# A change to a kernel

A Trainium2 kernel in raw Bass. Each change is traced through the code before it is run; then its result is given, and at the end why.

## The inputs

The reference program's inputs, by name, type and shape:

~~~text
x: float32 [4, 1024, 256]
ctx_1024: float32 [4, 154, 256]
g_xattn: float32 [1]
g_ffn: float32 [1]
L0_xattn_wq: float32 [16, 256, 16]
L0_xattn_bq: float32 [16, 16]
L0_xattn_wk: float32 [16, 256, 16]
L0_xattn_bk: float32 [16, 16]
L0_xattn_wv: float32 [16, 256, 16]
L0_xattn_bv: float32 [16, 16]
L0_xattn_wo: float32 [256, 256]
L0_xattn_bo: float32 [256]
L0_ffn_router_w: float32 [256, 16]
L0_ffn_expert_bias: float32 [16]
L0_ffn_shared_w1: float32 [1, 256, 1024]
L0_ffn_shared_w2: float32 [1, 256, 1024]
L0_ffn_shared_w3: float32 [1, 1024, 256]
L0_ffn_routed_w1: float32 [16, 256, 256]
L0_ffn_routed_w2: float32 [16, 256, 256]
L0_ffn_routed_w3: float32 [16, 256, 256]
~~~

## The kernel

This version passes the check below. Parts that the changes do not touch are left out, as marked.

~~~python
from contextlib import ExitStack
import concourse.bass as bass
from concourse import mybir
F32 = mybir.dt.float32
F32R = mybir.dt.float32r
I32 = mybir.dt.int32
U32 = mybir.dt.uint32
ALU = mybir.AluOpType
ACT = mybir.ActivationFunctionType
AX = mybir.AxisListType.X
P = 128
QUAD = 32
# ... lines 13 to 77 left out
    if kind in ("ST", "SA", "SE", "SF"):
        return "S"
    if kind in ("PV", "PV3", "VB"):
# ... lines 81 to 85 left out
    if kind in ("W0", "W1", "Q0", "Q1", "RT"):
        return "M"
    if kind in ("CT", "KB", "N0", "N1", "X0", "XX", "C0", "C1", "MT"):
# ... lines 89 to 93 left out
        for kind, u in step_events(q, chunks, "PE"):
# ... lines 95 to 103 left out
def flamingo_block(nc, x, ctx_in, g_xattn, g_ffn, wq, bq, wk, bk, wv, bv, wo, bo,
# ... lines 105 to 115 left out
    NT, NCH = T // P, T // CH
    GROUPS = H // 4
    ROWS = 3 * QUAD
    HALF = P // 2
    KW = 2 * KP + HALF
# ... lines 121 to 123 left out
    SH = sw1.shape[2]
    HT = SH // P
    assert SQ == 2 * CH and D == 2 * P and P < SK <= P + QUAD and HD == 16 and H == 16
# ... lines 127 to 136 left out
    def over(host, at, name, shape, dt=F32):
        return nc.alloc_sbuf_tensor_at(name, shape, dt, offset=place[host] + 4 * at)
# ... lines 139 to 141 left out
    TILES = (TOPK * T - E) // P + E
    TILES += TILES % 2
    assert TILES % NCH == 0
    slots_x = nc.dram_tensor("slots_x", [TILES * P, D], F32, kind="Internal").ap()
    slot_home = nc.dram_tensor("slot_home", [TILES * P, 2], I32, kind="Internal").ap()
    def after(eng, semaphore, value):
        if not isinstance(value, int) or value > 0:
            eng.wait_ge(semaphore, value)
    def chunk_tiles(q):
        return bass.ds(q * CHUNK_TILES, CHUNK_TILES)
# ... lines 152 to 154 left out
    xn2_rows = nc.dram_tensor("xn2_rows", [P, NT, D], F32, kind="Internal").ap()
    xn2T_cols = nc.dram_tensor("xn2T_cols", [P, KC, T], F32, kind="Internal").ap()
    key_rows = nc.dram_tensor("key_rows", [2, PAIRS, QUAD, B, 2 * KP], F32, kind="Internal").ap()
    value_rows = nc.dram_tensor("value_rows", [B, SK - P, H, HD + 1], F32, kind="Internal").ap()
    query_rows = nc.dram_tensor("query_rows", [NCH, 2, PAIRS, QUAD, CH], F32, kind="Internal").ap()
# ... lines 160 to 163 left out
    ident = sbuf("ident", [P, P])
    gates = sbuf("gates", [P, 2])
    tg = sbuf("tg", [P, 2])
    shared_w = sbuf("shared_w", [P, KC * 2 * SH + HT * D])
    s12 = shared_w[:, 0:KC * 2 * SH].rearrange("p (c u n) -> p c u n", c=KC, u=2)
    s3 = shared_w[:, KC * 2 * SH:].rearrange("p (m d) -> p m d", m=HT)
    with ExitStack() as st:
# ... lines 171 to 175 left out
        s12_hi = over("q_st0", 0, "s12_hi", [P, KC, 2, SH], F32R)
        s3_hi = over("q_st1", 0, "s3_hi", [P, HT, D], F32R)
        s12_lo = over("shared_w", 0, "s12_lo", [P, KC, 2, SH], F32R)
        s3_lo = over("shared_w", KC * 2 * SH, "s3_lo", [P, HT, D], F32R)
        assert place["q_st1"] == place["q_st0"] + 4 * KC * 2 * SH
        q_st.append(over("shared_w", 0, "q_st2", [ROWS + 2, PAIRS, CH], F32R))
        at = PAIRS * CH
        kf = over("shared_w", at, "kf", [P, 2, KP])
        kh, kl = (over("shared_w", at + (2 * n + 1) * 2 * KP, f"k{n}", [P, 2, 2 * KP], F32R) for n in range(2))
        assert at + 5 * 2 * KP <= KC * 2 * SH + HT * D
# ... lines 186 to 194 left out
        v_main = sb("v_main", [P, B, H, QUAD])
# ... lines 196 to 222 left out
        gated = over("no_home", 0, "gated", [P, 4, TOPK, E])
# ... lines 224 to 228 left out
        def bank(q, kind, u=0):
# ... lines 230 to 282 left out
        def keys_of(p):
            first = p * KW
            if p < HALF_PAIRS:
                return first, first + 2 * P, slice(first, first + 2 * SK)
            return first + 2 * RP, first - HALF, slice(first + 2 * (KP - SK), first + 2 * KP)
        def group_pairs(g):
            return g, HALF_PAIRS + g
        with nc.Block() as block:
            @block.sync
            def _(sp):
# ... lines 293 to 296 left out
                def load_x(first, last, done):
                    sp.dma_start(x_chunks[:, first:last], x_t[:, first:last]).then_inc(done, 16)
# ... lines 299 to 305 left out
                def load_keys(b):
# ... lines 307 to 309 left out
                    for part, src in enumerate((0, 1, 0)):
                        sp.dma_start(
                            raw(k_st[b % 2][QUAD * part:QUAD * (part + 1), :]).rearrange(
# ... lines 313 to 325 left out
                def load_queries(e, c):
# ... lines 327 to 330 left out
                    for part, src in enumerate((0, 0, 1)):
                        sp.dma_start(raw(q_st[e % 3][QUAD * part:QUAD * (part + 1), half, :]),
                                     query_rows[e, src, half].rearrange("j r n -> r j n")
                                     ).then_inc(q_loaded[e % 3][c], 16)
                def load_remaining_values(b):
                    after(sp, pv_done, 8 * b)
                    sp.wait_ge(v_stored, 16 * (b + 1))
                    for j in range(4):
                        at = HALF * (j // 2) + 2 * (RP - REM) * (j // 2) + j % 2
                        first = 8 * (j // 2) + j % 2
                        sp.dma_start(v_rem[at:at + 2 * REM - 1:2, :, QUAD * j:QUAD * j + HV],
                                     value_rows[b, :, first:first + 7:2, :]).then_inc(v_loaded, 16)
# ... lines 343 to 354 left out
                def step(q):
                    n, e, r = q + 1, q + 2, q - 1
                    for kind, u in step_events(q, NCH, "SP"):
# ... lines 358 to 382 left out
                        if kind == "ZS":
                            count = TILES // NCH // len(BACK["ZS"])
                            first = q * (TILES // NCH) + u * count
                            part = slice(first, first + count)
# ... lines 387 to 412 left out
            def _(pool):
# ... lines 414 to 419 left out
                def select(ap, pattern, base, mult):
                    const(g.affine_select(out=ap, in_=ap, compare_op=ALU.not_equal, fill=1.0, base=base,
                                          pattern=pattern, channel_multiplier=mult))
                const(g.memset(ident[:], 0.0))
                select(ident[:], [[-1, P]], 0, 1)
# ... lines 425 to 432 left out
                const(g.iota(no_home[:, :, 0], pattern=[[0, TILES]], base=T, channel_multiplier=0))
                const(g.iota(iota_e[:], pattern=[[1, E]], base=0, channel_multiplier=0,
# ... lines 435 to 440 left out
                def route_step(r, u):
# ... lines 442 to 448 left out
                    if u == 8:
                        pool.wait_ge(homes_cleared, 16)
                        last = g.tensor_tensor(gated[:], hot[:, t], score[:].rearrange(
                            "p t (o e) -> p t o e", o=1).to_broadcast([P, 4, TOPK, E]), ALU.mult)
                    if u == 10:
                        last = g.tensor_tensor(gate[:, t, :], gate[:, t, :], tg[:, 1:2].rearrange(
                            "p (t k) -> p t k", t=1).to_broadcast([P, 4, TOPK]), ALU.mult)
# ... lines 456 to 461 left out
                def step(q):
                    n, e, r = q + 1, q + 2, q - 1
                    for kind, u in step_events(q, NCH, "POOL"):
                        if kind == "P1":
# ... lines 466 to 469 left out
                            g.tensor_tensor(nb[:], nm[:], rstd[:], ALU.mult).then_inc(rstd_ready, 1)
                        if kind == "P2":
# ... lines 472 to 475 left out
                            g.tensor_tensor(nb2[:], nm2[:], rstd2[:], ALU.mult).then_inc(rstd2_ready, 1)
# ... lines 477 to 490 left out
            def _(act):
# ... lines 492 to 524 left out
                def high_down_weights():
                    act.wait_ge(st_done, 20 * NCH)
                    for m in range(0, HT, 4):
# ... lines 528 to 605 left out
            def _(dve):
                v = nc.vector
                dve.wait_ge(consts_done, IDENT)
                v.reduce_sum(mask_sum[:], ident[:].rearrange("p (n d) -> p n d", d=HD), AX).then_inc(mask_step, 1)
# ... lines 610 to 612 left out
                def split_keys(b):
# ... lines 614 to 616 left out
                    for i in range(2):
                        last = v.tensor_scalar(by_head[0][:, :, :, i], kf[:], head_mask[:, i:i + 1], None, ALU.mult)
                    last.then_inc(kh_ready, 1)
                    dve.wait_ge(kh_ready, b + 1)
                    for i in range(2):
                        last = v.scalar_tensor_tensor(by_head[1][:, :, :, i], kf[:], head_mask[:, i:i + 1],
                                                      by_head[0][:, :, :, i].bitcast(F32), ALU.mult, ALU.subtract)
# ... lines 624 to 635 left out
                def row(q, t):
                    return x_sb[:, bass.ds(q * CHUNK_TILES + t, 1), :].rearrange("p o d -> p (o d)")
                def moments(q, st_, mv_, ve_, nm_, step_sem, ve_read):
# ... lines 639 to 644 left out
                    v.tensor_scalar(nm_[:], mv_[:, :, 0], -1.0, None, ALU.mult)
# ... lines 646 to 675 left out
                def low_down_weights():
                    for m in range(0, HT, 4):
# ... lines 678 to 680 left out
                def divide(q, g):
# ... lines 682 to 687 left out
                    v.tensor_tensor(
# ... lines 689 to 691 left out
                        ALU.mult).then_inc(ctxn_ready, 1)
                def step(q):
                    n, e, r = q + 1, q + 2, q - 1
                    if q == 0:
                        dve.wait_ge(tg_ready, 1)
                        dve.wait_ge(rest_loaded, N_REST)
                        v.tensor_scalar(bo_sb[:], bo_sb[:], tg[:, 0:1], None, ALU.mult).then_inc(bo_ready, 1)
                    for kind, u in step_events(q, NCH, "DVE"):
# ... lines 700 to 707 left out
                        if kind in ("W0", "W1"):
# ... lines 709 to 712 left out
                            two = x_sb[:, bass.ds(r * CHUNK_TILES + 2 * c, 2), :]
                            v.scalar_tensor_tensor(two, M[:].rearrange("p (t d) -> p t d", t=2), tg[:, 0:1],
                                                   two, ALU.mult, ALU.add).then_inc(att_ready, 1)
# ... lines 716 to 753 left out
            def _(pe):
# ... lines 755 to 789 left out
                def turn_context(b, into):
                    for c in range(KC):
                        turn(into[:, c * SK:c * SK + P], ctx_sb[:, 0, b, c * P:(c + 1) * P], ident[:])
                        last = turn(into[:, c * SK + P:(c + 1) * SK], ctx_sb[0:REM, 1, b, c * P:(c + 1) * P],
                                    ident[0:REM, 0:REM])
# ... lines 795 to 813 left out
                def turn_chunk(into, src, c, done):
                    for t in range(CHUNK_TILES):
                        last = turn(into[:, t * P:(t + 1) * P], src[:, t, c * P:(c + 1) * P], ident[:])
                    last.then_inc(done, 1)
                def weigh_values(q, g):
# ... lines 819 to 823 left out
                    for j in range(4):
                        head = 8 * (j // 2) + 2 * g + j % 2
                        mm(PV[QUAD * j:QUAD * (j + 1), :], v_main[:, b, head, :], probs[:, g % 2, j, :],
# ... lines 827 to 829 left out
                def turn_sums(q, g):
                    pe.wait_ge(oT_ready, 4 * q + g + 1)
                    for t in range(CHUNK_TILES):
                        last = turn(PV[:, t * P:(t + 1) * P], oT[:, t * P:(t + 1) * P], ident[:])
# ... lines 834 to 836 left out
                def step(q):
                    n, e, r = q + 1, q + 2, q - 1
                    for kind, u in step_events(q, NCH, "PE"):
# ... lines 840 to 883 left out
                        if kind == "MT":
                            pe.wait_ge(sa_read, 32 * (n + 1))
                            for t in range(CHUNK_TILES):
                                last = turn(T0[0:H, t * P:(t + 1) * P], mx[:, t].rearrange("p i c -> p (i c)"), ident[:])
# ... lines 888 to 897 left out
                        if kind == "ST":
# ... lines 899 to 904 left out
                            if i < 4:
                                p = group_pairs(g)[i // 2]
                                first = keys_of(p)[0] + i % 2
                                last = mm(into, keys[:, first:first + 2 * P - 1:2], q_st[q % 3][:, p, :],
                                          start=True, stop=True)
                            else:
                                for p in group_pairs(g):
                                    first = keys_of(p)[1]
                                    last = mm(into, keys[:, first:first + P], q_st[q % 3][:, p, :],
# ... lines 914 to 931 left out
    with ExitStack() as st:
        def sb(name, shape, dt=F32):
            return sbuf(name, shape, dt, st)
        def ps(name):
            return st.enter_context(nc.psum_tensor(name, [P, CH], F32))
        TILE_TURNS = 6
        YS = 4
        MAX_TILES = T // P
        NR = RH // P
        x_rows = slots_x
        shared_hi = sb("shared_hi", [P, KC * 2 * SH + HT * D])
        assert place["shared_hi"] == place["q_st0"]
        act_all = sb("act_all", [P, 8, CH])
        w12 = sb("w12", [P, E, KC, 2 * RH])
        w3 = sb("w3", [P, E, NR, D])
        w12_lo = over("w12", 0, "w12_lo", [P, E, KC, 2 * RH], F32R)
        w12_hi = over("shared_w", 0, "w12_hi", [P, E, KC, 2 * RH], F32R)
        assert place["act_all"] + 4 * 8 * CH == place["shared_w"] + 4 * E * KC * 2 * RH
        expert_words = KC * 2 * RH
        up_only = [e for e in range(E) if e * expert_words < KC * 2 * SH
                   or 0 <= e * expert_words - (KC * 2 * SH + HT * D) < KC * 2 * SH]
        split_order = up_only + [e for e in range(E) if e not in up_only]
        LATE = E - 4 * KC * CH // (NR * D)
        assert 2 * LATE >= E
        xT, xT_hi, xT_lo = ([over("w3", LATE * NR * D + (2 * part + i) * KC * CH, f"{name}{i}", [P, KC, CH], dt)
                             for i in range(2)] for name, part, dt in (("xT", 0, F32), ("xT_hi", 1, F32R), ("xT_lo", 0, F32R)))
        act_s, act_hi, act_lo = ([over("act_all", (4 * part + i) * CH, f"{name}{i}", [P, CH], dt) for i in range(4)]
                                 for name, part, dt in (("act_s", 0, F32), ("act_hi", 1, F32R), ("act_lo", 0, F32R)))
        iota_p = sb("iota_p", [P, MAX_TILES])
        iota_t = sb("iota_t", [1, TILES])
        before = sb("before", [P, P])
        ones = sb("ones", [P, P])
        warm = sb("warm", [P, 2])
        home = sb("home", [P, NT], I32)
        N = NT * E
# ... lines 967 to 979 stand in the diff
                          for part, name in enumerate(("xsT_hi", "xsT_lo")))
        hidT = [over("hots", i * D, f"hidT{i}", [P, NR, P]) for i in range(2)]
        assert TOPK * NT * E >= 4 * D and NT * E >= 2 * D and place["ones"] == place["before"] + 4 * P and D == 2 * P
        count_e, pad_e, end_e = sb("count_e", [P, E]), sb("pad_e", [P, E]), sb("end_e", [P, E])
        shift_e = sb("shift_e", [P, E])
# ... lines 985 to 991 stand in the diff
        free_all = over("hid1", 96, "free_all", [E + 1, P])
        left_at = over("hid1", 96 + P, "left_at", [P, E])
        first, last_ = (sb(n, [P, E + 1]) for n in ("first", "last_"))
        from_, to = (sb(n, [E + 1, 1]) for n in ("from_", "to"))
        row_of, nr_p = sb("row_of", [P, 2 * E + 1]), sb("nr_p", [P, E])
        place_nr = over("xs0", 0, "place_nr", [P, P])
        left = over("x_sb", 2 * CHUNK_TILES * D, "left", [P, E, P])
        spare = over("slot_f", 0, "spare", [P, TILES])
        home_f, home_at = over("x_sb", 3 * D, "home_f", [P, TILES]), over("x_sb", 3 * D + TILES, "home_at", [P, TILES], I32)
        idx = [sb(f"idx{i}", [P, CHUNK_TILES, TOPK], I32) for i in range(2)]
        home_now = [sb(f"home_now{i}", [P, CHUNK_TILES, TOPK, 2], I32) for i in range(2)]
        homes = over("x_sb", 0, "homes", [P, TILES, 2], I32)
        tile_homes = sb("tile_homes", [P, YS], I32)
        tile_home = [tile_homes[:, i:i + 1] for i in range(YS)]
        EARLY = 2 * CHUNK_TILES * D // (KC * 2 * RH)
        rows = [w12[:, 0:EARLY].rearrange("p e c n -> p (e c n)").rearrange("p (i t d) -> p i t d", i=2, d=D)[:, i]
                for i in range(2)]
        gates_in = homes[:].bitcast(F32)
        out_rows = out.rearrange("b q d -> (b q) d")
        out_t = out_rows.rearrange("(c p t) d -> p c t d", p=P, t=CHUNK_TILES)
        bank = [ps(f"bank{i}") for i in range(8)]
        w12_loaded, w12_hi_ready = sem("w12_loaded"), sem("w12_hi_ready")
        w12_ready = sem("w12_ready")
        we_loaded = sem("we_loaded")
        iotas_done = sem("iotas_done")
        xT_loaded = [sem(f"xT_loaded{i}") for i in range(2)]
        steps = sem("steps")
        ranks_done, ranks_kept = sem("ranks_done"), sem("ranks_kept")
        slots_ready = sem("slots_ready")
        tiles_ready = sem("tiles_ready")
        xT_hi_ready, xT_ready = sem("xT_hi_ready"), sem("xT_ready")
        h_done, silu_ready, prod_ready = sem("h_done"), sem("silu_ready"), sem("prod_ready")
        act_hi_ready, act_ready = sem("act_hi_ready"), sem("act_ready")
        act_used, y_added = sem("act_used"), sem("y_added")
        rows_loaded = [sem(f"rows_loaded{i}") for i in range(2)]
# ... lines 1027 to 1035 left out
        ys_stored = [sem(f"ys_stored{i}") for i in range(YS)]
# ... lines 1037 to 1041 left out
        def run_tiles(eng, first, last, step, turn=TILE_TURNS):
            turns = (last - first) // turn
            with eng.Fori(0, turns) as j:
                for i in range(turn):
                    step(j * turn + first + i, (first + i) % 4)
            for t in range(first + turns * turn, last):
# ... lines 1048 to 1051 left out
                for i in range(2):
                    step(j * 2 + 1 + i, 1 - i)
            step(NCH - 1, 1)
        with nc.Block() as block:
            @block.sync
            def _(sp):
                for i in range(2):
                    sp.dma_start(xT[i][:], xn2T_cols[:, :, i * CH:(i + 1) * CH]).then_inc(xT_loaded[i], 16)
                for i in range(2):
                    sp.dma_start(rows[i], xn2_rows[:, i * CHUNK_TILES:(i + 1) * CHUNK_TILES, :]
                                 ).then_inc(rows_loaded[i], 16)
                def load_w12(experts):
                    for kc in range(KC):
                        for u, w in enumerate((rw1, rw2)):
                            sp.dma_start(w12[:, experts, kc, u * RH:(u + 1) * RH],
                                         w[experts, kc * P:(kc + 1) * P, :].rearrange("e p n -> p e n")
                                         ).then_inc(w12_loaded, 16)
                def load_w3(experts):
                    for r in range(NR):
                        sp.dma_start(w3[:, experts, r, :],
                                     rw3[experts, r * P:(r + 1) * P, :].rearrange("e p n -> p e n")
                                     ).then_inc(we_loaded, 16)
                load_w12(slice(EARLY, E))
                sp.wait_ge(slots_ready, 1)
                sp.wait_ge(tiles_ready, 1)
                load_w3(slice(0, LATE))
                def store_base(c):
                    sp.wait_ge(y_added, c + 1)
                    sp.dma_start(out_t[:, c], x_chunks[:, c]).then_inc(base_stored, 16)
                for j in range(1, NCH // 2):
                    for i in range(2):
                        c = j * 2 + i
                        sp.wait_ge(h_done, HT * (c - 1))
                        sp.dma_start(xT[i][:], xn2T_cols[:, :, c * CH:(c + 1) * CH]).then_inc(xT_loaded[i], 16)
                        if c >= 3:
                            store_base(c - 3)
# ... lines 1088 to 1099 stand in the diff
                sp.wait_ge(left_marked, 1)
                load_tile(0, 0)
                load_tile(1, 1)
                sp.wait_ge(h_done, NCH * HT)
                load_w3(slice(LATE, E))
                store_base(NCH - 1)
                sp.wait_ge(base_stored, 16 * NCH)
                sp.dma_start(homes[:], slot_home.rearrange("(t p) o -> p t o", p=P), allow_slow_non_contiguous=True
# ... lines 1108 to 1114 stand in the diff
                count = [0]
                def const(ins):
                    ins.then_inc(iotas_done, 1)
                    count[0] += 1
                    pool.wait_ge(iotas_done, count[0])
                fl = dict(allow_small_or_imprecise_dtypes=True)
                const(g.iota(home[:].rearrange("p (c t) -> p c t", t=CHUNK_TILES),
                             pattern=[[CH, NCH], [1, CHUNK_TILES]], base=0, channel_multiplier=CHUNK_TILES))
# ... lines 1123 to 1129 stand in the diff
                const(g.memset(row_of[:], 0.0))
                const(g.iota(row_of[:, E:E + 1], pattern=[[0, 1]], base=0, channel_multiplier=CHUNK_TILES, **fl))
                const(g.memset(ones[:], 1.0))
                const(g.memset(zero_row[:], 0.0))
                const(g.affine_select(out=before[:], in_=ones[:], compare_op=ALU.is_gt, fill=0.0, base=0,
                                      pattern=[[1, P]], channel_multiplier=-1))
                assert count[0] == IOTAS
                pool.wait_ge(slots_ready, 1)
                def place(c, i, j):
                    after(pool, rows_placed[i], j * N_SCATTER)
                    pool.sem_inc(pool_holds, 1)
                    g.tensor_copy(idx[i][:], slot[:, chunk_tiles(c), :]).then_inc(idx_ready, 1)
                    g.tensor_copy(home_now[i][:, :, :, 0], home[:, chunk_tiles(c)].rearrange(
                        "p (t o) -> p t o", o=1).to_broadcast([P, CHUNK_TILES, TOPK])).then_inc(idx_ready, 1)
                    g.tensor_copy(home_now[i][:, :, :, 1].bitcast(F32), gate[:, chunk_tiles(c), :]).then_inc(idx_ready, 1)
                    pool.wait_ge(idx_ready, 3 * c + 3)
                    pool.wait_ge(rows_loaded[i], j * 16 + 16)
                    pool.sem_inc(pool_holds, 1)
                    for t in range(CHUNK_TILES):
                        for k in range(TOPK):
                            at_slot = bass.IndirectOffsetOnAxis(ap=idx[i][:, t, k:k + 1], axis=0)
                            pool.indirect_dma_start(out=x_rows, out_offset=at_slot, in_=rows[i][:, t, :],
                                                    in_offset=None).then_inc(rows_placed[i], 16)
                            pool.indirect_dma_start(out=slot_home, out_offset=at_slot, in_=home_now[i][:, t, k, :],
                                                    in_offset=None).then_inc(rows_placed[i], 16)
                place(0, 0, 0)
                place(1, 1, 0)
                with pool.Fori(1, NCH // 2) as j:
# ... lines 1158 to 1179 stand in the diff
                run_tiles(pool, YS + 2, TILES, store_tile, 2 * YS)
            @block.scalar
            def _(act):
                s = nc.scalar
                s.activation(warm[:], tg[:], ACT.Silu)
                def high_xT(c, i):
                    act.wait_ge(xT_loaded[i], (c - i) * 8 + 16)
                    s.copy(xT_hi[i][:], xT[i][:]).then_inc(xT_hi_ready, 1)
                def keep_ranks():
                    act.wait_ge(ranks_done, 1)
                    s.copy(rank[:], bank[4][:].rearrange("p (t e) -> p t e", e=E)).then_inc(ranks_kept, 1)
                    s.copy(total[:], bank[5][:].rearrange("p (t e) -> p e t", e=E)).then_inc(ranks_kept, 1)
                def shared(c, i):
                    for m in range(HT):
                        n = c * HT + m
                        if m == 0 and isinstance(c, int) and c == 0:
                            high_xT(0, 0)
                            keep_ranks()
                        act.wait_ge(h_done, n + 1)
                        after(act, act_used, n - 3)
                        s.activation(act_s[m % 4][:], bank[m % 2][:], ACT.Silu).then_inc(silu_ready, 1)
                        act.wait_ge(prod_ready, n + 1)
                        s.copy(act_hi[m % 4][:], act_s[m % 4][:]).then_inc(act_hi_ready, 1)
                        if m == 3 and not (isinstance(c, int) and c == NCH - 1):
                            high_xT(c + 1, 1 - i)
                run_chunks(act, shared)
                act.wait_ge(w12_loaded, 16 * 4 * KC)
                act.wait_ge(h_done, NCH * HT)
                for n, e in enumerate(split_order):
                    if n == len(up_only):
                        act.wait_ge(act_used, NCH * HT)
                    s.copy(w12_hi[:, e], w12[:, e]).then_inc(w12_hi_ready, 1)
                def turn_in(t, i):
                    act.wait_ge(xs_turned, t + 1)
                    after(act, up_done, t - 1)
# ... lines 1215 to 1232 left out
            def _(dve):
                v = nc.vector
                done = [0]
                def then(ins):
                    done[0] += 1
                    ins.then_inc(steps, 1)
                    dve.wait_ge(steps, done[0])
                def over_e(ap):
                    return ap.rearrange("p (o e) -> p o e", o=1).to_broadcast([P, NT, E])
                def count_tokens():
                    then(v.tensor_tensor_scan(upto[:].rearrange("p e t -> p (e t)"), total[:].rearrange("p e t -> p (e t)"),
                                              zero_row, 0.0, ALU.add, ALU.add))
                    then(v.tensor_copy(end_e[:], upto[:, :, NT - 1]))
                    then(v.tensor_copy(count_e[:, 0:1], end_e[:, 0:1]))
                    then(v.tensor_tensor(count_e[:, 1:E], end_e[:, 1:E], end_e[:, 0:E - 1], ALU.subtract))
                def count_tiles():
                    cmp = tmp[:].rearrange("p t e -> p (t e)").rearrange("p (e n) -> p e n", e=E)
                    then(v.tensor_tensor(cmp, count_e[:].rearrange("p (e o) -> p e o", o=1).to_broadcast([P, E, MAX_TILES]),
                                         iota_p[:].rearrange("p (o n) -> p o n", o=1).to_broadcast([P, E, MAX_TILES]),
                                         ALU.is_gt))
                    then(v.reduce_sum(pad_e[:], cmp, AX))
                    then(v.tensor_tensor(shift_e[:], count_e[:], end_e[:], ALU.subtract))
                    then(v.tensor_tensor_scan(end_e[:], pad_e[:], zero_row[:, 0:E], 0.0, ALU.add, ALU.add))
                    then(v.tensor_tensor(pad_e[:], end_e[:], pad_e[:], ALU.subtract))
                    then(v.scalar_tensor_tensor(shift_e[:], pad_e[:], float(P), shift_e[:], ALU.mult, ALU.add))
                def place_tokens():
                    then(v.tensor_tensor(upto[:], upto[:], total[:], ALU.subtract))
                    then(v.tensor_tensor(tmp[:], rank[:], upto[:].rearrange("p e t -> p t e"), ALU.add))
                    then(v.tensor_tensor(tmp[:], tmp[:], over_e(shift_e[:]), ALU.add))
                def pick_slots():
                    for k in range(TOPK):
                        then(v.tensor_tensor(total[:].rearrange("p e t -> p (e t)").rearrange("p (t e) -> p t e", e=E),
                                             hot[:, :, k, :], tmp[:], ALU.mult))
                        then(v.reduce_sum(slot_f[:, :, k], total[:].rearrange("p e t -> p (e t)").rearrange(
                            "p (t e) -> p t e", e=E), AX))
                    v.tensor_copy(slot[:], slot_f[:]).then_inc(slots_ready, 1)
                def tiles_experts():
                    then(v.tensor_tensor(tile_cmp[:], end_e[0:1, :].rearrange("p (o e) -> p o e", o=1).to_broadcast(
# ... lines 1271 to 1280 stand in the diff
                    then(v.memset(last_[:], float(TILES)))
                    then(v.tensor_copy(last_[:, 0:E], end_e[:]))
                    for column, ends in ((from_, first), (to, last_)):
                        then(v.tensor_tensor(ends[0:E + 1, :], ends[0:E + 1, :], ident[0:E + 1, 0:E + 1], ALU.mult))
                        then(v.reduce_sum(column[:], ends[0:E + 1, :], AX))
                    then(v.tensor_scalar(span[:], tile_nr[0:E + 1, :], from_[:], None, ALU.is_ge))
                    then(v.scalar_tensor_tensor(span[:], tile_nr[0:E + 1, :], to[:], span[:], ALU.is_lt, ALU.mult))
                def count_left():
                    then(v.tensor_tensor(shift_e[:], end_e[:], pad_e[:], ALU.subtract))
                    then(v.scalar_tensor_tensor(shift_e[:], shift_e[:], -float(P), count_e[:], ALU.mult, ALU.add))
                    then(v.scalar_tensor_tensor(left_at[:], hots[:, 0, :], 8.0 * P, rank[:, 0, :], ALU.mult, ALU.subtract))
                    then(v.scalar_tensor_tensor(left_at[:], count_e[:], float(P), left_at[:], ALU.is_lt, ALU.mult))
                    then(v.scalar_tensor_tensor(left_at[:], left_at[:], float(P), shift_e[:], ALU.add, ALU.add))
                    then(v.memset(odd[:, 0:TILES:2], 0.0))
                    then(v.tensor_scalar(odd[:, 1:TILES:2], tile_nr[:, 1:TILES:2], end_e[:, E - 1:E], None, ALU.is_ge))
                    v.tensor_tensor(left_at[:], left_at[:], nr_p[:], ALU.add).then_inc(tiles_ready, 1)
                def mark_left():
                    dve.wait_ge(tiles_ready, 1)
                    dve.wait_ge(base_stored, 16 * (NCH - 2))
                    v.tensor_tensor(left[:], place_nr[:].rearrange("p (o n) -> p o n", o=1).to_broadcast([P, E, P]),
                                    left_at[:].rearrange("p (e o) -> p e o", o=1).to_broadcast([P, E, P]), ALU.is_equal
                                    ).then_inc(left_marked, 1)
                def keep_free():
                    dve.wait_ge(free_turned, 1)
                    v.tensor_copy(free_all[:], bank[5][0:E + 1, 0:P]).then_inc(free_found, 1)
                def keep_spare():
                    dve.wait_ge(spread, 1)
                    v.scalar_tensor_tensor(spare[:], bank[4][:, 0:TILES], float(-T), odd[:], ALU.add, ALU.add
                                           ).then_inc(spread_kept, 1)
                def find_homes():
                    dve.wait_ge(homes_loaded, 16)
                    dve.wait_ge(spread_kept, 1)
                    then(v.tensor_copy(home_f[:], homes[:, :, 0]))
                    then(v.scalar_tensor_tensor(spare[:], home_f[:], float(T), spare[:], ALU.is_ge, ALU.mult))
                    then(v.tensor_tensor(home_at[:], home_f[:], spare[:], ALU.add))
# ... lines 1316 to 1319 left out
                def shared(c, i):
                    first = isinstance(c, int) and c == 0
                    for m in range(HT):
                        n = c * HT + m
                        if first:
                            if m == 0:
                                low_xT(0, 0)
                        dve.wait_ge(silu_ready, n + 1)
                        v.tensor_tensor(act_s[m % 4][:], act_s[m % 4][:], bank[2 + m % 2][:], ALU.mult
                                        ).then_inc(prod_ready, 1)
                        dve.wait_ge(act_hi_ready, n + 1)
                        v.tensor_tensor(act_lo[m % 4][:], act_s[m % 4][:], act_hi[m % 4][:].bitcast(F32), ALU.subtract
                                        ).then_inc(act_ready, 1)
                        if m == 3 and not (isinstance(c, int) and c == NCH - 1):
                            low_xT(c + 1, 1 - i)
                        if m == 1 and not first:
                            add_outputs(c - 1)
                        if m == 3 and isinstance(c, int) and c == NCH - 1:
                            mark_left()
                        if first:
                            if m == 0:
                                dve.wait_ge(ranks_kept, 2)
                                count_tokens()
                            elif m == 1:
                                count_tiles()
                            elif m == 2:
                                place_tokens()
                            elif m == 4:
                                pick_slots()
                            elif m == 5:
                                tiles_experts()
                                count_left()
                def add_outputs(c):
                    dve.wait_ge(act_used, c * HT + HT)
                    for t in range(CHUNK_TILES):
                        row = x_sb[:, bass.ds(c * CHUNK_TILES + t, 1), :].rearrange("p o d -> p (o d)")
                        last = v.scalar_tensor_tensor(row, bank[4 + t][:, 0:D], tg[:, 1:2], row, ALU.mult, ALU.add)
                    last.then_inc(y_added, 1)
                run_chunks(dve, shared)
# ... lines 1359 to 1367 stand in the diff
                                    ).then_inc(w12_ready, 1)
                def low_xs(t, i):
                    dve.wait_ge(xsT_hi_ready, t + 1)
                    v.tensor_tensor(xsT_lo[i][:], bank[i][:, 0:D].rearrange("p (c k) -> p c k", c=KC),
                                    xsT_hi[i][:].bitcast(F32), ALU.subtract).then_inc(xsT_ready, 1)
                def hidden(t, i):
                    dve.wait_ge(sil_ready, t + 1)
                    v.tensor_tensor(hid[i][:], hid[i][:], bank[2 + i][:, RH:2 * RH], ALU.mult).then_inc(hid_ready, 1)
                def turn_hidden(t, i):
                    dve.wait_ge(hid_turned, t + 1)
                    after(dve, down_done, t - 1)
                    v.tensor_copy(hidT[i][:], bank[4 + i][:, 0:RH].rearrange("p (c k) -> p c k", c=NR)
                                  ).then_inc(hidT_ready, 1)
                def outputs(t, i):
                    dve.wait_ge(down_done, t + 1)
# ... lines 1383 to 1389 stand in the diff
                low_xs(0, 0)
                low_xs(1, 1)
                hidden(0, 0)
                low_xs(2, 0)
                hidden(1, 1)
                turn_hidden(0, 0)
                find_homes()
                low_xs(3, 1)
                hidden(2, 0)
                turn_hidden(1, 1)
                outputs(0, 0)
                low_xs(4, 0)
                hidden(3, 1)
                turn_hidden(2, 0)
                outputs(1, 1)
                def tile_step(t, k):
                    i = k % 2
                    if not isinstance(t, int) or t + 3 < TILES:
                        low_xs(t + 3, 1 - i)
                    hidden(t + 2, i)
                    turn_hidden(t + 1, 1 - i)
                    outputs(t, k)
                for t in range(2, YS):
                    tile_step(t, t)
                run_tiles(dve, YS, TILES - 2, tile_step, 2 * YS)
                turn_hidden(TILES - 1, 1)
                outputs(TILES - 2, YS - 2)
                outputs(TILES - 1, YS - 1)
            @block.tensor
            def _(pe):
                mm, turn = nc.tensor.matmul, nc.tensor.transpose
                pe.wait_ge(iotas_done, IOTAS)
                mm(bank[4][:], before[:], hots[:].rearrange("p t e -> p (t e)"), start=True, stop=True)
                mm(bank[5][:], ones[:], hots[:].rearrange("p t e -> p (t e)"), start=True, stop=True
                   ).then_inc(ranks_done, 1)
                def three_passes(out_, lhs_hi, lhs_lo, rhs_hi, rhs_lo, start, stop):
# ... lines 1426 to 1428 left out
                def shared(c, i):
                    first = isinstance(c, int) and c == 0
                    pe.wait_ge(xT_ready, c + 1)
                    for m in range(HT):
                        n = c * HT + m
# ... lines 1434 to 1440 left out
                        last.then_inc(h_done, 1)
                        if m >= 2:
                            down_shared(c, m - 2)
                        elif not first:
                            down_shared(c - 1, HT - 2 + m)
                def down_shared(c, m):
                    pe.wait_ge(act_ready, c * HT + m + 1)
                    if isinstance(c, int) and c == 0:
# ... lines 1449 to 1452 left out
                    for t in range(CHUNK_TILES):
                        rows_ = slice(t * P, (t + 1) * P)
                        last = three_passes(bank[4 + t][:, 0:D], act_hi[m % 4][:, rows_], act_lo[m % 4][:, rows_],
                                            s3_hi[:, m, :], s3_lo[:, m, :], m == 0, m == HT - 1)
                    last.then_inc(act_used, 1)
                run_chunks(pe, shared)
                down_shared(NCH - 1, HT - 2)
                down_shared(NCH - 1, HT - 1)
                pe.wait_ge(tiles_ready, 1)
                def expert(t):
                    return pe.value_load(tile_e[0:1, bass.ds(t, 1)], min_val=0, max_val=E - 1)
                def turn_in(t, i):
                    pe.wait_ge(xs_loaded[i], (t - i) * 8 + 16)
                    after(pe, xsT_ready, t - 1)
                    for kc in range(KC):
                        last = turn(bank[i][:, kc * P:(kc + 1) * P], xs[i][:, kc * P:(kc + 1) * P], ident[:])
                    last.then_inc(xs_turned, 1)
                def up(t, i, e):
                    pe.wait_ge(xsT_ready, t + 1)
                    after(pe, hid_ready, t - 1)
                    for kc in range(KC):
                        hi, lo = (w[:, bass.ds(e, 1), kc, :].rearrange("p o n -> p (o n)") for w in (w12_hi, w12_lo))
# ... lines 1475 to 1477 left out
                def turn_hidden(t, i):
                    pe.wait_ge(hid_ready, t + 1)
                    after(pe, hidT_ready, t - 1)
                    for r in range(NR):
                        last = turn(bank[4 + i][:, r * P:(r + 1) * P], hid[i][:, r * P:(r + 1) * P], ident[:])
                    last.then_inc(hid_turned, 1)
                def down(t, i, e):
                    pe.wait_ge(hidT_ready, t + 1)
                    after(pe, ys_ready, t - 1)
                    for r in range(NR):
                        last = mm(bank[6 + i][:, 0:D], hidT[i][:, r, :],
                                  w3[:, bass.ds(e, 1), r, :].rearrange("p o n -> p (o n)"),
# ... lines 1490 to 1493 left out
                for e in range(E + 1):
                    last = mm(bank[5][0:E + 1, 0:P], row_of[:, E - e:2 * E + 1 - e], left[:, e, :] if e < E else ident[:],
# ... lines 1496 to 1540 left out
def kernel(**inputs):
# ... lines 1542 to 1547 left out
    for name in _INS:
        a = _np.ascontiguousarray(inputs[name])
        arrays[f"in_{name}_dram"] = a
        args.append(nc.dram_tensor(f"in_{name}_dram", a.shape, _mybir.dt.from_np(a.dtype), kind="ExternalInput").ap())
    shape = inputs["x"].shape
    args.append(nc.dram_tensor("out_dram", shape, _mybir.dt.float32, kind="ExternalOutput").ap())
    flamingo_block(nc, *args)
    return _run(nc, [arrays], core_ids=[0]).results[0]["out_dram"]
~~~

## The check

Each version is built for the chip and then run in the instruction-level simulator with its race detector on. The run must end, and the outputs must be finite and agree with the reference within bounds. A version can fail by a data race, a semaphore race, a deadlock, NaN or inf, wrong values, a read of memory that it has not written, or a refusal by the build. The simulator fills memory that was never written with NaN and refuses most reads of bytes that still belong to an earlier tile.

## Change 1, to the kernel above

~~~diff
--- before.py
+++ after.py
@@ -967,13 +967,14 @@
         scratch = w3[:, 0:LATE].rearrange("p e r d -> p (e r d)")
         assert TILES * E + 5 * N <= LATE * NR * D
         tile_cmp = scratch[0:1, 0:TILES * E].rearrange("p (t e) -> p t e", e=E)
-        inner = scratch[0:1, 0:TILES]
+        alone = scratch[0:1, 0:TILES - 1]
         at = TILES * E
         total, upto = (scratch[:, at + i * N:at + (i + 1) * N].rearrange("p (e t) -> p e t", e=E) for i in range(2))
         zero_row = scratch[:, at + 2 * N:at + 3 * N]
         tmp, rank = (scratch[:, at + i * N:at + (i + 1) * N].rearrange("p (t e) -> p t e", e=E) for i in (3, 4))
         xs = [sb(f"xs{i}", [P, D]) for i in range(2)]
         hid = [sb(f"hid{i}", [P, D]) for i in range(2)]
+        ticks = nc.dram_tensor("ticks", [YS, QUAD], F32, kind="Internal").ap()
         ys = [over("before", 0, "ys0", [P, D]), sb("ys1", [P, D])]
         ys += [over("x_sb", (i + 1) * D, f"ys{2 + i}", [P, D]) for i in range(YS - 2)]
         xsT_hi, xsT_lo = ([over("hot", (2 * part + i) * D, f"{name}{i}", [P, KC, P], F32R) for i in range(2)]
@@ -985,7 +986,7 @@
         slot_f = sb("slot_f", [P, NT, TOPK])
         slot = sb("slot", [P, NT, TOPK], I32)
         tile_f, tile_e = sb("tile_f", [1, TILES]), sb("tile_e", [1, TILES], I32)
-        landed, same = over("hid0", 0, "landed", [1, TILES + YS]), over("hid1", 0, "same", [1, TILES])
+        landed, same = over("hid0", 0, "landed", [1, TILES + YS]), over("hid1", 0, "same", [1, TILES + 1])
         tile_wait = sb("tile_wait", [1, TILES], I32)
         span, tile_nr = (over("hid0", 96 + i * TILES, n, [(E + 1, P)[i], TILES]) for i, n in enumerate(("span", "tile_nr")))
         odd = over("hid1", 0, "odd", [P, TILES])
@@ -1088,12 +1089,13 @@
                     for i in range(2):
                         sp.wait_ge(rows_placed[i], j * N_SCATTER)
                         sp.dma_start(rows[i], xn2_rows[:, chunk_tiles(j * 2 + i), :]).then_inc(rows_loaded[i], 16)
-                for c in range(NCH - 3, NCH - 1):
-                    sp.wait_ge(h_done, HT * (c + 2))
-                    store_base(c)
+                sp.wait_ge(h_done, HT * (NCH - 1))
+                store_base(NCH - 3)
                 for i in range(2):
                     sp.wait_ge(rows_placed[i], NCH // 2 * N_SCATTER)
                 load_w12(slice(0, EARLY))
+                sp.wait_ge(h_done, HT * NCH)
+                store_base(NCH - 2)
                 def load_tile(t, i):
                     after(sp, xs_turned, t - 1)
                     sp.dma_start(xs[i % 2][:], x_rows[bass.ds(t * P, P), :]).then_inc(xs_loaded[i % 2], 16)
@@ -1108,7 +1110,7 @@
                              ).then_inc(homes_loaded, 16)
                 run_tiles(sp, 2, TILES, load_tile)
                 for i in range(YS):
-                    sp.wait_ge(ys_stored[i], 16 * (TILES // YS))
+                    sp.wait_ge(ys_stored[i], 16 * (TILES // YS) + 16)
             @block.gpsimd
             def _(pool):
                 g = nc.gpsimd
@@ -1123,7 +1125,7 @@
                 const(g.iota(iota_p[:], pattern=[[P, MAX_TILES]], base=0, channel_multiplier=0, **fl))
                 const(g.iota(iota_t[:], pattern=[[1, TILES]], base=0, channel_multiplier=0, **fl))
                 const(g.iota(landed[:].rearrange("p (n i) -> p n i", i=YS), pattern=[[16, TILES // YS + 1], [0, YS]],
-                             base=0, channel_multiplier=0, **fl))
+                             base=16, channel_multiplier=0, **fl))
                 const(g.iota(tile_nr[:], pattern=[[1, TILES]], base=0, channel_multiplier=0, **fl))
                 const(g.iota(nr_p[:], pattern=[[0, E]], base=0, channel_multiplier=1, **fl))
                 const(g.iota(place_nr[:], pattern=[[1, P]], base=0, channel_multiplier=0, **fl))
@@ -1158,22 +1160,24 @@
                     for i in range(2):
                         place(j * 2 + i, i, j)
                 def store_tile(t, i):
-                    first = isinstance(t, int) and t < YS + 2
-                    if not first:
-                        prior = pool.value_load(tile_wait[0:1, bass.ds(t, 1)], min_val=16, max_val=16 * (TILES // YS))
+                    if not isinstance(t, int) or t >= 1:
+                        prior = pool.value_load(tile_wait[0:1, bass.ds(t, 1)], min_val=16, max_val=16 * (TILES // YS) + 16)
                     pool.wait_ge(home_ready, t + 1)
                     pool.wait_ge(ys_ready, t + 1)
-                    if first and t >= 1:
-                        pool.wait_ge(ys_stored[(t - 1) % YS], 16 * ((t - 1) // YS + 1))
-                    if not first:
-                        pool.wait_ge(ys_stored[(i - 2) % YS], (t - 2 - (i - 2) % YS) * (16 // YS) + 16)
+                    if not isinstance(t, int) or t >= 2:
+                        pool.wait_ge(ys_stored[(i - 2) % YS], (t - 2 - (i - 2) % YS) * (16 // YS) + 32)
                         pool.sem_inc(pool_holds, 1)
+                    if not isinstance(t, int) or t >= 1:
                         pool.wait_ge(ys_stored[(i - 1) % YS], prior)
                     pool.sem_inc(pool_holds, 1)
                     pool.indirect_dma_start(
                         out=out_rows, out_offset=bass.IndirectOffsetOnAxis(ap=tile_home[i], axis=0),
                         in_=ys[i][:], in_offset=None, compute_op=ALU.add).then_inc(ys_stored[i], 16)
                 pool.wait_ge(tiles_ready, 1)
+                for i in range(YS):
+                    pool.dma_start(ticks[i:i + 1, :], ident[0:1, 0:QUAD]).then_inc(ys_stored[i], 16)
+                for i in range(YS):
+                    pool.wait_ge(ys_stored[i], 16)
                 pool.wait_ge(base_stored, 16 * NCH)
                 for t in range(YS + 2):
                     store_tile(t, t % YS)
@@ -1271,10 +1275,11 @@
                         [1, TILES, E]), iota_t[:].rearrange("p (t o) -> p t o", o=1).to_broadcast([1, TILES, E]), ALU.is_le))
                     then(v.reduce_sum(tile_f[:], tile_cmp[:], AX))
                     then(v.tensor_scalar(tile_e[:], tile_f[:], float(E - 1), None, ALU.min))
+                    then(v.memset(same[:], 0.0))
                     then(v.tensor_tensor(same[:, 1:TILES], tile_f[:, 1:TILES], tile_f[:, 0:TILES - 1], ALU.is_equal))
-                    then(v.memset(inner[:, TILES - 1:TILES], 0.0))
-                    then(v.tensor_tensor(inner[:, 1:TILES - 1], same[:, 1:TILES - 1], same[:, 2:TILES], ALU.mult))
-                    then(v.scalar_tensor_tensor(tile_wait[:, 1:TILES], inner[:, 1:TILES], -16.0, landed[:, YS:YS + TILES - 1],
+                    then(v.tensor_tensor(alone[:], same[:, 0:TILES - 1], same[:, 2:TILES + 1], ALU.max))
+                    then(v.tensor_tensor(alone[:], alone[:], same[:, 1:TILES], ALU.mult))
+                    then(v.scalar_tensor_tensor(tile_wait[:, 1:TILES], alone[:], -16.0, landed[:, YS:YS + TILES - 1],
                                                 ALU.mult, ALU.add))
                     then(v.tensor_copy(first[:, 0:E], pad_e[:]))
                     then(v.tensor_copy(first[:, E:E + 1], end_e[:, E - 1:E]))
@@ -1359,9 +1364,9 @@
                 for n, e in enumerate(split_order):
                     if n == 2:
                         add_outputs(NCH - 1)
-                    if n == 4:
+                    if n == 10:
                         keep_free()
-                    if n == 6:
+                    if n == 13:
                         keep_spare()
                     dve.wait_ge(w12_hi_ready, n + 1)
                     v.tensor_tensor(w12_lo[:, e], w12[:, e], w12_hi[:, e].bitcast(F32), ALU.subtract
@@ -1383,7 +1388,7 @@
                     if isinstance(t, int) and t < YS:
                         pass
                     else:
-                        dve.wait_ge(ys_stored[i], (t - i) * (16 // YS))
+                        dve.wait_ge(ys_stored[i], (t - i) * (16 // YS) + 16)
                     v.tensor_copy(tile_home[i], home_at[:, bass.ds(t, 1)]).then_inc(home_ready, 1)
                     v.tensor_scalar(ys[i][:], bank[6 + i % 2][:, 0:D], gates_in[:, bass.ds(t, 1), 1], None, ALU.mult
                                     ).then_inc(ys_ready, 1)
~~~

### Trace

1. The hunks, in order.
- Scratch: `inner` (`TILES` words) becomes `alone = scratch[0:1, 0:TILES - 1]`. A new DRAM tensor `ticks` is `[YS, QUAD]`.
- `same` over `hid1` grows to `TILES + 1`.
- SP: `store_base(NCH - 2)` moves behind `load_w12(slice(0, EARLY))` and a wait for `h_done` at `HT * NCH`.
- SP end: the `ys_stored` waits gain 16.
- Pool: `landed` starts at 16.
- `store_tile`: guards and thresholds change, and four tick DMAs precede it.
- DVE `tiles_experts`: `same` is cleared, `alone` is computed, and `tile_wait` reads `alone`.
- DVE split loop: `keep_free` and `keep_spare` move to n = 10 and n = 13.
- `outputs`: the `ys_stored` wait gains 16.

2. Sizes. `hots` is viewed as NT*E columns against a PSUM bank of CH columns. With CH = 512 and the printed views, a consistent example is E = 16, NT = 32, T = 4096, TOPK = 2. Then `(8192 - 16) // 128 + 16` = 63 + 16 = 79, rounded up to 80 = TILES, and NCH = 8. The operand question below does not depend on these numbers.

3. `same` at 81 words stays below word 96 of `hid1`, where `free_all` starts. `odd` shares words 0 to 79, but its writers are in `count_left`, called after `tiles_experts` on DVE. Every `then` waits for its own step. `landed` is 84 words, also below 96, where `span` starts in `hid0`. These overlays close.

4. New use of `same`. `v.memset(same[:], 0.0)` clears entries 0..80. The comparison then fills 1..79, so entries 0 and 80 are defined zeros. The first new product is `v.tensor_tensor(alone[:], same[:, 0:TILES - 1], same[:, 2:TILES + 1], ALU.max)`. The inputs span 0..78 and 2..80, 79 elements each, and `alone[:]` has 79. The second multiplies by `same[:, 1:TILES]`, entries 1..79, again 79. The widths agree. `alone` lies over the start of `tile_cmp`, whose reader, the `reduce_sum`, completed earlier through `then`. The storage is free.

5. Meaning of the index: `alone[k] = max(same[k], same[k+2]) * same[k+1]`. Entry k describes tile k+1: entry 0 describes tile 1 and entry 78 describes tile 79. For `tile_wait[:, 1:TILES]` the matching operand is all 79 entries, from 0.

6. The reader is `v.scalar_tensor_tensor(tile_wait[:, 1:TILES], alone[:, 1:TILES], -16.0, landed[:, YS:YS + TILES - 1], ...)`. The output covers 1..79, 79 elements. `landed` covers 4..82, 79 elements. `alone[:, 1:TILES]` asks for 1..79 of an access pattern whose free size is 79, with last index 78. Does the slice have a legal reading? Under a NumPy-style clip it is 1..78, 78 elements, against 79 in the other input and the output. Under a bounds check it is past the end. Neither reading gives a legal elementwise instruction. In the old code `inner` had 80 entries, so `inner[:, 1:TILES]` was 79 wide and in range.

7. Could the slice pass unchecked? It would then read scratch word 79, left over from `tile_cmp`, and every tile would take the flag of the next one. Tile 1 would take `alone[1]`, the flag of tile 2. If tiles 2 and 3 share the expert that tile 1 begins, tile 1 would drop its wait for tile 0, although the two may add to the same token rows. That would be a race between accumulating DMAs; the Trainium skill's page on DMA says nothing holds the destination between an accumulate's read and write. This branch needs a builder without a bound check. The passing code writes stepped ends such as `at + 2 * REM - 1` and `first + 2 * P - 1` with care to stay inside the tensor, which fits a checked end. How the builder rejects the slice is not shown.

8. Semaphore values. Each tick adds 16 to one `ys_stored[i]`. Pool waits for 16 on all four before any store, so no tick is in flight beside a tile's increment. For t = 4, DVE waits `ys_stored[0] >= (4 - 0) * 4 + 16` = 32: tick plus tile 0. For t = 2, Pool waits `ys_stored[0] >= (2 - 2 - 0) * 4 + 32` = 32, tile 0. For t = 79, i = 3, it waits `ys_stored[1] >= (77 - 1) * 4 + 32` = 336 = 16 * 20 + 16, exactly twenty stores and the tick. `landed[4 + t - 1]` for t = 1 is 32, and with a flag set it is 16, already met by the tick. The final SP wait of 336 on each slot agrees. These counts close.

9. Tick operands: `ident[0:1, 0:QUAD]` goes to `ticks[i:i + 1, :]`, 32 words each, distinct rows, F32 to F32. `ident` was written in the first phase, and this is only a read. Nothing else touches `ticks`.

10. SP reorder. `mark_left` waits `base_stored >= 16 * (NCH - 2)` = 96, which chunks 0..5 supply. `store_base(5)` comes before the moved part and needs `y_added` 6, given in chunk 6 at m = 1. Chunk 6's store now follows `h_done` 64 when HT = 8. The last up-projections depend on products DVE makes after `mark_left` at m = 3, if the omitted PE waits guard the banks as their reuse implies. SP does not hold `mark_left` back. Chunk 7's store and the `16 * NCH` total remain, so all eight stores are issued. No cycle shows.

11. `keep_free` and `keep_spare` move from n = 4 and 6 to n = 10 and 13, still in order and within E = 16 passes. `find_homes` waits for `spread_kept` afterwards. Some PE lines around the free-slot matmuls are left out, so nothing is concluded from them.

12. Weighing. The counts, the ticks, the storage and the store order trace cleanly. The fault is `alone[:, 1:TILES]`: one past a 79-entry view, or one element short of its partners. It is met while the instruction stream is built, before any schedule exists. The fallback, an unchecked slice, would give misaligned flags and a possible race, ranked second. The forecast is a refusal by the build.

Verdict before the run: the build refuses it (chance of passing: 5 in 100).

### Result

The version passed the check. It also gave the right result on a Trainium2 chip.

## Why change 1 passed

A near version failed with a semaphore race:

~~~text
SemaphoreRace: Pool (I-5212) waits for semaphore $224 ys_stored0 >= 16, which can be met by Pool (I-5189) (incremented it to 16) and also by Pool (I-5199) (incremented it to 32): on hardware the wait may pass after either.
~~~

From that version to this one:

~~~diff
--- before.py
+++ after.py
@@ -1177,4 +1177,6 @@
                 for i in range(YS):
                     pool.dma_start(ticks[i:i + 1, :], ident[0:1, 0:QUAD]).then_inc(ys_stored[i], 16)
+                for i in range(YS):
+                    pool.wait_ge(ys_stored[i], 16)
                 pool.wait_ge(base_stored, 16 * NCH)
                 for t in range(YS + 2):
~~~

The easiest place to break is the relaxed wait. For tile 1, `landed` gives 32. With its flag set, `tile_wait` gives 16, so `pool.wait_ge(ys_stored[(i - 1) % YS], prior)` asks slot 0 for 16, the value after the tick.

The near version issues the ticks but lacks `pool.wait_ge(ys_stored[i], 16)`. Nothing then orders the increment of tile 0's store after that of slot 0's tick. The message reports that I-5212, waiting for 16, can be met by I-5189 (to 16) or I-5199 (to 32). In program order the first Pool increment of `ys_stored[0]` is its tick and the second is tile 0's store, so these are the two. The added loop makes Pool see 16 on every slot before any store, so the later wait is already met by the tick alone. The deciding rule is behind the message: an increment that could meet a wait in place of one that it counts must be ordered after that wait or after the increments that the wait counts.

The other risk is dropping the wait for tile t-1. The flag needs `same[:, 1:TILES]`, so both tiles have the same `tile_f` (one expert, or both past the last expert's end), and a second equal neighbour. An expert's last of two tiles keeps the full wait. Its padding homes are likely tokens of the first column (`row_of` steps by `CHUNK_TILES`), and those of them that are routed to this expert have its lowest ranks, in its first tile. With three or more tiles, the first tile is at least two back, which the unconditional t-2 wait covers.

Harm on a chip from the near version: not run.

The trace in hindsight. Step 6 went wrong: it quoted the reader as `alone[:, 1:TILES]`. The added line in the diff reads `alone[:]`, whose 79 entries match `tile_wait[:, 1:TILES]` and `landed[:, YS:YS + TILES - 1]`. The old slice on `inner` was carried over without rereading the added line. Step 5 had already derived that entry k serves tile k+1, which is exactly the alignment `alone[:]` needs. Step 7's shifted flags and step 12's refusal fall with it; the passing version has neither fault.

Step 8's counts hold, and it correctly noted that Pool waits for all four ticks, so that no tick is in flight beside a tile's increment. It did not ask why a relaxed tile may overlap tile t-1: no step tested `same[k]`, `same[k+1]`, `same[k+2]` against experts of one, two and three tiles. The sizes in step 2 are an example, not printed constants.

To carry over. When a dummy increment is added so that a lowered wait threshold is met from the start, check that any real increment of the same semaphore is ordered after it or after the lowered wait. Before reporting a width mismatch, reread the operand in the added line itself.
